# A change to a kernel

A Trainium2 kernel in Tile. Each change is traced through the code before it is run; then its result is given, and at the end why.

## The inputs

The reference program's inputs, by name, type and shape:

~~~text
x: float32 [4, 256, 56, 56]
L0_conv_w1: float32 [32, 256]
L0_conv_b1: float32 [32]
L0_conv_w2: float32 [32, 256]
L0_conv_b2: float32 [32]
L0_conv_w3: float32 [256, 256]
L0_conv_b3: float32 [256]
L0_conv_wp: float32 [2, 2]
L0_conv_bp: float32 [2]
L0_conv_bn1_g: float32 [34]
L0_conv_bn1_b: float32 [34]
L0_conv_bn1_m: float32 [34]
L0_conv_bn1_v: float32 [34]
L0_conv_cw1: float32 [32, 34]
L0_conv_bn2_g: float32 [32]
L0_conv_bn2_b: float32 [32]
L0_conv_bn2_m: float32 [32]
L0_conv_bn2_v: float32 [32]
L0_conv_cw2: float32 [32, 32]
L0_conv_cb2: float32 [32]
L1_attn_qkv_w: float32 [768, 256]
L1_attn_qkv_b: float32 [768]
L1_attn_proj_w: float32 [256, 256]
L1_attn_proj_b: float32 [256]
L1_ffn_attention_mask: float32 [8, 1, 1, 4096]
L1_ffn_wr: float32 [256, 1]
L1_ffn_br: float32 [1]
L1_ffn_w1: float32 [256, 1024]
L1_ffn_b1: float32 [1024]
L1_ffn_w2: float32 [1024, 256]
L1_ffn_b2: float32 [256]
~~~

## The kernel

This version passes the check below. Parts that the changes do not touch are left out, as marked.

~~~python
from contextlib import ExitStack
import concourse.bass as bass
import concourse.tile as tile
from concourse import mybir
from concourse._compat import with_exitstack
F32 = mybir.dt.float32
I32 = mybir.dt.int32
AF = mybir.ActivationFunctionType
ALU = mybir.AluOpType
AX = mybir.AxisListType
PSUM = bass.MemoryType.PSUM
DRAM = bass.MemoryType.DRAM
P = 128
NB = 4
C = 256
H = W = 56
HW = H * W
KS = 7
PAD = 3
KK = KS * KS
WP = W + 2 * PAD
REL = 32
SH = 8
BN_EPS = GN_EPS = 1e-5
LN_EPS = 1e-5
NH = 8
DH = 32
# ... lines 28 to 30 left out
TOPK = int(0.5 * HW) - 1
CH = 8 * W
NCH = HW // CH
NT = (HW + P - 1) // P
TB = 112
NTB = HW // TB
ROW_N = C + 4
SHIFTS = (28, 24, 20, 16, 12, 8, 4, 0)
COLS = (
# ... lines 40 to 46 left out
def view(t, offset, dims):
    return bass.AP(t.tensor, t.offset + offset, [list(t.ap[0])] + [list(d) for d in dims])
def bn_affine(nc, pool, par, n, eps, tag):
    s = pool.tile([n, 1], F32, tag=f"{tag}s", name=f"{tag}s")
    nc.scalar.activation(s, par[:, 3:4], AF.Sqrt, bias=eps)
    nc.vector.reciprocal(s, s)
    nc.vector.tensor_tensor(s, s, par[:, 0:1], ALU.mult)
    t = pool.tile([n, 1], F32, tag=f"{tag}t", name=f"{tag}t")
    nc.vector.tensor_tensor(t, s, par[:, 2:3], ALU.mult)
    nc.vector.tensor_tensor(t, par[:, 1:2], t, ALU.subtract)
    return s, t
ROW, COLUMN = 0, 1
SLOTS = (
    [(ki, 0, COLUMN, 4) for ki in range(KS)]
    + [(0, kj, ROW, 4) for kj in range(4, KS)]
# ... lines 62 to 93 stand in the diff
    dram = ctx.enter_context(tc.tile_pool(name="conv_dram", bufs=1, space=DRAM))
    x3d = dram.tile([NB, REL, NPL, PLANE], F32, name="x3d")
    a1d = dram.tile([NB, REL, HW], F32, name="a1d")
# ... lines 97 to 104 stand in the diff
    nc.scalar.dma_start(gavg, d["gavg"])
    w12 = const.tile([P, 2, 2 * REL], F32, name="w12")
    nc.scalar.dma_start(w12, d["w12T"].rearrange("(c p) o -> p c o", p=P))
    w3 = const.tile([P, 2, C], F32, name="w3")
    nc.scalar.dma_start(w3, d["w3T"].rearrange("(c p) o -> p c o", p=P))
    cw1 = const.tile([P, P], F32, name="cw1")
    nc.scalar.dma_start(cw1, d["cw1_diag"])
    cw1p = const.tile([8, P], F32, name="cw1p")
    nc.scalar.dma_start(cw1p, d["cw1_pos"])
    cw2 = const.tile([P, P], F32, name="cw2")
    nc.scalar.dma_start(cw2, d["cw2_diag"])
    turn = const.tile([P, 2, P], F32, name="turn")
    nc.scalar.dma_start(turn, d["turn"])
    same = const.tile([P, P], F32, name="same")
    nc.scalar.dma_start(same, d["same"])
    eps = const.tile([P, 1], F32, name="eps")
    nc.vector.memset(eps, GN_EPS)
# ... lines 122 to 145 stand in the diff
        mv = sp.tile([P, 2, 2], F32, tag="mv", name=f"mv{n}")
        ts = held.pop(("xa", n))
        for q in range(NCH):
            for c in range(2):
                ve.bn_stats(st[:, c, q], ts[q][:, c])
# ... lines 151 to 156 stand in the diff
        te.matmul(pm[:, 0:2], gavg, mv[:, :, 0], start=True, stop=True)
        yield
        gm = sp.tile([P, 2], F32, tag="gm", name=f"gm{n}")
        ve.tensor_copy(gm, pm[:, 0:2])
        dv = sp.tile([P, 2], F32, tag="dv", name=f"dv{n}")
        ve.tensor_tensor(dv, mv[:, :, 0], gm, ALU.subtract)
        ve.tensor_tensor(dv, dv, dv, ALU.mult)
        ve.tensor_tensor(dv, dv, mv[:, :, 1], ALU.add)
        pv = mm.tile([P, 512], F32, tag="mm", name=f"pv{n}")
        te.matmul(pv[:, 0:2], gavg, dv, start=True, stop=True)
        rs = sp.tile([P, 2], F32, tag="rs", name=f"rs{n}")
        se.activation(rs, pv[:, 0:2], AF.Sqrt, bias=eps)
        yield
        ve.reciprocal(rs, rs)
        sh = sp.tile([P, 2], F32, tag="sh", name=f"sh{n}")
        ve.scalar_tensor_tensor(sh, gm, -1.0, rs, ALU.mult, ALU.mult)
        held["norm", n] = sh, rs
# ... lines 174 to 196 stand in the diff
        less = pp.tile([8 * NS, 3 * FB4], F32, name="less")
# ... lines 198 to 206 stand in the diff
                at = b * FB4 + i * (W - PAD)
                src = bordersd[:, :, at : at + 1]
                nc.scalar.dma_start(
                    edge[:, b, :, :, i],
                    bass.AP(
                        src.tensor, src.offset,
# ... lines 213 to 245 stand in the diff
        f = slice(q * CH, (q + 1) * CH)
        at = f"{n}_{q}"
        t = held.pop(("xb", n, q))
        for c in range(2):
# ... lines 250 to 265 stand in the diff
        yield
        for g in range(2):
            pt = mm.tile([P, 512], F32, tag="mm", name=f"p3_{at}_{g}")
            for c in range(2):
                te.matmul(
                    pt[:, :CH], w3[:, c, g * P : (g + 1) * P], t[:, c],
                    start=c == 0, stop=c == 1,
# ... lines 273 to 343 stand in the diff
        return view(y[:pn], t * FB4 + PAD, [[W, (e - t) * RB], [1, INNER]])
# ... lines 345 to 357 stand in the diff
                a1[:pn].unsqueeze(1).to_broadcast([pn, m, RB, W]),
                bass.AP(
                    first.tensor, first.offset,
                    [list(first.ap[0]), [step, m], [WP, RB], [1, W]],
                ),
                ALU.subtract,
            )
        def bend(i):
            a, z = GROUPS[i]
            se.activation(y1[: size(a), a:z], y1[: size(a), a:z], AF.Relu)
        def hidden(t, e):
            p1 = p1s[t] = mm.tile([P, 512], F32, tag="mm", name=f"p1_{k}_{t}")
            n = (e - t) * RB * INNER
            te.matmul(
                p1[:, :n], cw1[: size(t)], inner(y1, t, e, size(t)),
                start=True, stop=border is None, skip_group_check=True,
            )
            if border is not None:
                te.matmul(
                    p1[:, :n], cw1p, inner(held.pop(("pos", k, t)), 0, e - t, 8),
                    start=False, stop=True, skip_group_check=True,
                )
# ... lines 380 to 388 stand in the diff
            t, e = HALVES[i]
            n = RB * 2 * PAD
            pn = size(t)
            be = p1s["placed", i] = yp.tile(
                [P, HALVES[0][1] * n], F32, tag="be", name=f"be_{k}_{i}", bufs=2
            )
            ve.scalar_tensor_tensor(
                be[:pn, : (e - t) * n], p1s.pop(("borders", i))[:pn, : (e - t) * n], s2[:pn],
                near[:pn, 1 if border is None else border, t * n : e * n],
                ALU.mult, ALU.add,
            )
        def bend_borders(i):
            t, e = HALVES[i]
            pn = size(t)
            n = RB * 2 * PAD
            se.activation(
                outer(y2, t, e, pn),
                p1s.pop(("placed", i))[:pn, : (e - t) * n].rearrange(
                    "p (r i w) -> p r i w", i=2, w=PAD
                ),
                AF.Relu,
            )
# ... lines 411 to 417 stand in the diff
        def bend_more(t, e):
            p1 = p1s.pop(t)
            n = RB * INNER
            for a in range(t, e):
                pn = size(a)
                se.activation(
                    inner(y2, a, a + 1, pn),
                    p1[:pn, (a - t) * n : (a - t + 1) * n].rearrange("p (h w) -> p h w", w=INNER),
                    AF.Relu, bias=tb[:pn, a : a + 1], scale=s2[:pn],
                )
        def logits(t, e):
            p2 = p2s[t] = mm.tile([P, 2, 256], F32, tag="mm", name=f"p2_{k}_{t}")
# ... lines 430 to 433 left out
        def keep(t, e):
# ... lines 435 to 440 left out
        for i in range(4):
            yield "differ", i, differ, (i,)
            yield "bend", i, bend, (i,)
# ... lines 444 to 447 left out
        for i, pair in enumerate(pairs):
            yield "load_pos", 2 * i, load_pos, pair
            yield "hidden", 2 * i, hidden, pair
            yield "bend_more", 2 * i, bend_more, pair
            yield "logits", 2 * i, logits, pair
            yield "keep", 2 * i, keep, pair
# ... lines 454 to 460 stand in the diff
        def largest(*parts):
            for t, i, n in parts:
                m = z[: size(t), i : i + n, :FB4]
                ve.tensor_tensor(m, lg[: size(t), t : t + n], m, ALU.max)
        def split():
            se.activation(other, z[:, 1, :FB4], AF.Identity)
        def join():
            ve.tensor_tensor(mx, other, z[:, 0, :FB4], ALU.max)
        def turned(i):
            te.matmul(z[:, 1, :FB4], turn[:, i], mx, start=True, stop=True)
        def over_turned(i):
            ve.tensor_tensor(z[:, 1, :FB4] if i else mx, mx, z[:, 1, :FB4], ALU.max)
        def lower(a, e):
            pn = size(a)
            ve.tensor_tensor(
                lg[:pn, a:e], lg[:pn, a:e],
                z[:pn, 1:2, :FB4].to_broadcast([pn, e - a, FB4]), ALU.subtract,
            )
# ... lines 479 to 502 stand in the diff
        yield "split", 0, split, ()
        yield "join", 0, join, ()
        for i in range(2):
            yield f"turned_{i}", 0, turned, (i,)
            yield f"over_{i}", 0, over_turned, (i,)
        for i, part in enumerate(((0, 5), (5, 10), (10, 13))):
            yield f"lower_{i}", 0, lower, part
            yield f"exp_{i}", 0, exponents, part
        yield "add_up_0", 0, add_up, (0, 4)
        yield "add_up_1", 0, add_up, (4, NS)
        yield "gather", 0, gather, ()
        yield "spread", 0, spread, ()
# ... lines 515 to 521 stand in the diff
            e = exp[t] = exps.tile([P, FB4], F32, tag="exp", name=f"exp_{k}_{t}")
# ... lines 523 to 534 stand in the diff
        def add(t):
            done.append(t)
            if len(done) == 1:
                held["acc", k] = accp.tile([P, 512], F32, tag="acc", name=f"acc_{k}")
            acc = held["acc", k]
            pr = made.pop(t)
            for j in range(4):
                te.matmul(
                    acc[j * REL : (j + 1) * REL, : 2 * FB4], same[: size(t), :REL],
                    pr[: size(t), 2 * j : 2 * j + 2], start=len(done) == 1,
                    stop=len(done) == NS, skip_group_check=True,
                )
        def divide():
            o = smp.tile([P, 2, FB4], F32, tag="o", name=f"o_{k}")
            ve.tensor_tensor(
                o, held.pop(("acc", k))[:, : 2 * FB4].rearrange("p (s f) -> p s f", s=2),
                held.pop(("rz", k)).unsqueeze(1).to_broadcast([P, 2, FB4]), ALU.mult,
            )
            held["o", k] = o
        def more():
            nc.gpsimd.tensor_tensor(xr, xr, held.pop(("o", k)), ALU.add)
        def store():
# ... lines 557 to 582 stand in the diff
            step, rank = AT[name]
            parts.setdefault(k * ROUND + step + late, []).append((rank, do, of))
# ... lines 585 to 595 stand in the diff
            if r - 1 in plan:
                n, q = plan[r - 1]
                if q < 0:
                    held["xa", n] = [load(n, q) for q in range(3)]
                else:
                    held["xb", n, q] = load(n, q)
        for make, first in ((relation, "differ"), (softmax, "begin"), (values, "weights")):
            k, off = divmod(step - AT[first][0], ROUND)
            if off == 0 and 0 <= k < nk:
                enter(k, make)
        for _, do, of in sorted(parts.pop(step, []), key=lambda p: p[0]):
            do(*of)
        side = [s for s in side if next(s, held) is not held]
    assert not parts and not side
class InOrder:
    def __init__(self, tc, engine):
        self.tc, self.engine = tc, engine
    def __getattr__(self, name):
        of = getattr(self.engine, name)
        return lambda *a, **k: self.tc.keep_in_program_order(of(*a, **k))
NP = DH * (DH - 1) // 2
NF = 512
# ... lines 618 to 624 stand in the diff
    tp = ctx.enter_context(tc.tile_pool(name="t", bufs=2))
    lnp = ctx.enter_context(tc.tile_pool(name="attn_ln", bufs=2))
    outp = ctx.enter_context(tc.tile_pool(name="attn_out", bufs=2))
    tkp = ctx.enter_context(tc.tile_pool(name="tokens", bufs=2))
    slp = ctx.enter_context(tc.tile_pool(name="select", bufs=1))
    mm = ctx.enter_context(tc.tile_pool(name="attn_mm", bufs=2, space=PSUM))
    accp = ctx.enter_context(tc.tile_pool(name="attn_acc", bufs=2, space=PSUM))
    sm = ctx.enter_context(tc.tile_pool(name="attn_sm", bufs=2, space=PSUM))
    inner = ctx.enter_context(ExitStack())
    xnp = inner.enter_context(tc.tile_pool(name="xn", bufs=2))
    kp = inner.enter_context(tc.tile_pool(name="k", bufs=3))
    php = inner.enter_context(tc.tile_pool(name="phi", bufs=2))
    cp = inner.enter_context(tc.tile_pool(name="coef", bufs=2))
    stp = inner.enter_context(tc.tile_pool(name="sums", bufs=1))
    qp = inner.enter_context(tc.tile_pool(name="q", bufs=2))
    ve, te, se, sy = (
        InOrder(tc, e) for e in (nc.vector, nc.tensor, nc.scalar, nc.sync)
    )
    par = const.tile([P, len(COLS)], F32, name="apar")
# ... lines 644 to 653 left out
    pairs = const.tile([P, NF], F32, name="pairs")
# ... lines 655 to 659 left out
    own = const.tile([P, 4, DH], F32, name="own")
# ... lines 661 to 665 left out
    mean_w = const.tile([P, P], F32, name="amean")
    nc.vector.memset(mean_w, 1.0 / C)
    eps = const.tile([P, 1], F32, name="aeps")
# ... lines 669 to 673 left out
    before = const.tile([TB, TB], F32, name="before")
# ... lines 675 to 688 left out
    xns, held, later = {}, {}, []
    def load(b, q, tag):
        t = tp.tile([P, 2, CH], F32, tag=tag, name=f"{tag}{b}_{q}")
        sy.dma_start(
            t, xs[b, :, q * CH : (q + 1) * CH].rearrange("(c p) f -> p c f", p=P)
        )
        return t
    def normalise(b, q):
        t = load(b, q, "t")
        yield
        p = sm.tile([P, 512], F32, tag="sm", name=f"mean_{b}_{q}")
        for c in range(2):
            te.matmul(p[:, :CH], mean_w, t[:, c], start=c == 0, stop=c == 1)
        xc = xns[b][:, :, q * CH : (q + 1) * CH]
        ve.tensor_tensor(xc, t, p[:, :CH].unsqueeze(1).to_broadcast([P, 2, CH]), ALU.subtract)
        sq = lnp.tile([P, 2, CH], F32, tag="sq", name=f"sq_{b}_{q}", bufs=1)
        se.activation(sq, xc, AF.Square)
        yield
        n = CH // 4
        p = sm.tile([P, 512], F32, tag="sm", name=f"var_{b}_{q}")
        for c in range(2):
            for j, r in enumerate(QUARTERS):
                te.matmul(
                    p[r, :n], mean_w[:, :DH], sq[:, c, j * n : (j + 1) * n],
                    start=c == 0, stop=c == 1, skip_group_check=True,
                )
        var = lnp.tile([P, n], F32, tag="var", name=f"var_{b}_{q}")
        ve.tensor_copy(var, p[:, :n])
        yield
        rs = lnp.tile([P, CH], F32, tag="rs", name=f"rs_{b}_{q}")
        r = lnp.tile([P, 4], F32, tag="dev", name=f"dev_{b}_{q}")
        sy.dma_start(
            r[:112],
            bass.AP(var.tensor, var.offset, [[var.ap[0][0] * DH, 4], [4, 28], [1, 4]]),
        )
        yield
        yield
        se.activation(r[:112], r[:112], AF.Sqrt, bias=eps[:112])
        yield
        ve.reciprocal(r[:112], r[:112])
        flat = dram.tile([1, CH], F32, tag="flat4", name=f"flat_{b}_{q}")
        sy.dma_start(flat.rearrange("r (a w) -> (r a) w", w=4), r[:112])
        sy.dma_start(rs, flat.to_broadcast([P, CH]))
        yield
        yield
        ve.tensor_tensor(xc, xc, rs.unsqueeze(1).to_broadcast([P, 2, CH]), ALU.mult)
    def keys(b, g):
        xn = xns[b]
        accs = accp.tile([P, 512], F32, tag="acc", name=f"accs_{b}_{g}")
        accq = accp.tile([P, 512], F32, tag="acc", name=f"accq_{b}_{g}")
        held["sums", b, g] = accs, accq
        vs, kts = {}, {}
        size = lambda m: min(P, HW - m * P)
# ... lines 742 to 763 left out
        def features(m):
            mn = size(m)
            kT = kts.pop(m)
            p = [
                mm.tile([P, 2, 512], F32, tag="mm", name=f"pf{i}_{b}_{g}_{m}") for i in range(2)
# ... lines 769 to 778 left out
        def add(m, phi):
            mn = size(m)
            v, ls = vs.pop(m), lss[m % NKV]
            first, last = m == 0, m == NT - 1
# ... lines 783 to 801 left out
        waiting = None
        for m in range(NT):
            phi = features(m)
            if waiting:
                add(*waiting)
# ... lines 807 to 812 left out
        add(*waiting)
    def coefficients(b, g):
        at = f"{b}_{g}"
# ... lines 816 to 822 left out
        line = cp.tile([P, 1], F32, tag="line", name=f"line_{at}")
# ... lines 824 to 875 left out
        gram, line = held["form", b, g]
# ... lines 877 to 895 left out
    def queries(b):
        def add(q, g, k, phi):
            cf, cd = held["coef", b, g]
            if k == 0:
                held["acc"] = accp.tile([P, 512], F32, tag="acc", name=f"acc_{b}_{q}_{g}")
            acc = held["acc"]
# ... lines 902 to 916 left out
        waiting = None
        for q in range(NCH):
            for g in range(2):
# ... lines 920 to 924 left out
                for k in range(FB):
                    qT = held["q", b, q][0]
                    p = [
                        mm.tile([P, 2, 512], F32, tag="mm", name=f"pg{k}{i}_{b}_{q}_{g}")
# ... lines 929 to 936 left out
                    for i in range(2):
                        se.activation(
                            phi[:, 2 * i : 2 * i + 2, :CH], p[i][:, :, :CH], AF.Square,
                            bias=unit[:, int(k == FB - 1) : int(k == FB - 1) + 1],
                        )
                    if waiting:
                        add(*waiting)
                    waiting = q, g, k, phi
                    yield
        add(*waiting)
    def divide(b, q, g, av):
# ... lines 948 to 968 left out
        for h, to in enumerate(QUARTERS):
# ... lines 970 to 977 left out
    def tokens_out(b, q, both):
        t = load(b, q, "tr")
        if q == 0:
            held["rows", b] = slp.tile([TB, NTB, ROW_N], F32, tag="rows", name=f"rows_{b}")
            held["w", b] = slp.tile([TB, NTB], F32, tag="w", name=f"w_{b}", bufs=2)
        rows = held["rows", b][:, q * 4 : q * 4 + 4]
# ... lines 984 to 1006 left out
        dev = tkp.tile([TB, 4], F32, tag="dev", name=f"devt_{b}_{q}")
# ... lines 1008 to 1035 left out
    def select(b):
        rows, w = held.pop(("rows", b)), held.pop(("w", b))
# ... lines 1038 to 1077 left out
            sums = slp.tile([NTB, TB], F32, tag="blocks", name=f"blocks{name}_{b}")
# ... lines 1079 to 1084 left out
        more, equal = small(NTB, "more"), small(NTB, "equal")
# ... lines 1086 to 1091 left out
        te.matmul(p, ones, per, start=True, stop=True)
# ... lines 1093 to 1108 left out
        to = small(NTB, "to", I32)
        ve.tensor_copy(to, place)
        ve.tensor_tensor(rows[:, :, C], w, more, ALU.mult)
        own_at = rows.bitcast(I32)[:, :, C + 1]
        ve.tensor_scalar(own_at, number, float(b * HW), None, ALU.add)
        yield
        for m in range(NTB):
            nc.gpsimd.indirect_dma_start(
                us[b], bass.IndirectOffsetOnAxis(ap=to[:, m : m + 1], axis=0), rows[:, m], None
            )
            if m % 2:
                yield
    def aside():
        later[:] = [s for s in later if next(s, held) is not held]
    def run(steps):
        for _ in steps:
# ... lines 1125 to 1135 stand in the diff
        for g in range(2):
            run(keys(b, g))
            later.append(coefficients(b, g))
            aside()
        later.append(project(b, 0))
        for _ in range(5):
            aside()
        run(queries(b))
    inner.close()
    fp = ctx.enter_context(tc.tile_pool(name="ffn", bufs=2))
    w1 = fp.tile([P, 2, FF], F32, name="w1", bufs=1)
    sy.dma_start(w1, d["ffn_w1"].rearrange("(c p) o -> p c o", p=P))
# ... lines 1148 to 1151 left out
    blocks = (TOPK + TB - 1) // TB
    parts = [(b, m, min(4, blocks - m)) for b in range(NB) for m in range(0, blocks, 4)]
    def fetch(i):
        b, m, k = parts[i]
        rows = fp.tile([TB, 4, ROW_N], F32, tag="rows", name=f"frows_{i}", bufs=3)
# ... lines 1157 to 1160 left out
    def turn(i):
        k = parts[i][2]
        rows = held["part", i]
        p = mm.tile([P, 2, 512], F32, tag="mm", name=f"ft_{i}")
# ... lines 1165 to 1173 left out
    def first(i):
# ... lines 1175 to 1178 left out
            p = mm.tile([P, 2, 512], F32, tag="mm", name=f"ph_{i}_{f}")
# ... lines 1180 to 1190 left out
    def second(i):
        k = parts[i][2]
        rows, h = held.pop(("part", i)), held.pop(("h", i))
# ... lines 1194 to 1200 left out
            p = accp.tile([P, 2, C], F32, tag="acc", name=f"py_{i}_{m}")
# ... lines 1202 to 1225 left out
    for i in range(len(parts) + 1):
        if i < len(parts):
            turn(i)
        if i:
            run(second(i - 1))
        if i + 2 < len(parts):
            while later and parts[i + 2][0] == NB - 1:
                aside()
            fetch(i + 2)
        if i < len(parts):
            run(first(i))
    while later:
        aside()
def tile_hybrid(tc: tile.TileContext, d, out: bass.AP):
# ... lines 1240 to 1247 stand in the diff
    n = np.arange(NP)
    eye = np.eye(DH, dtype=np.float32)
    pairs = np.zeros((DH, NF), np.float32)
    pairs[i, n] = pairs[j, n] = 1
# ... lines 1252 to 1257 left out
    rest_to[:DH, :NF] = -0.5 * pairs
# ... lines 1259 to 1263 left out
    own = np.zeros((P, 4, DH), np.float32)
    own[np.arange(P), np.arange(P) // DH] = 1
    return {
        "pairs": np.tile(pairs, (4, 1)),
# ... lines 1268 to 1273 left out
def layouts(inputs):
# ... lines 1275 to 1302 left out
        return np.pad(lin, PAD, mode="reflect")
    def places(i, j):
# ... lines 1305 to 1307 left out
    loc_from = np.zeros((NS, 4, 2, 3 * FB4), np.float32)
    for t, (ki, kj, way, taps) in enumerate(SLOTS):
# ... lines 1310 to 1312 left out
    cw1 = c("cw1")
    return {
# ... lines 1315 to 1324 left out
        "same": np.tile(np.eye(REL, dtype=np.float32), (4, 4)),
# ... lines 1326 to 1365 left out
~~~

## The check

Each version is built for the chip and then run in the instruction-level simulator with its race detector on. The run must end, and the outputs must be finite and agree with the reference within bounds. A version can fail by a data race, a semaphore race, a deadlock, NaN or inf, wrong values, a read of memory that it has not written, or a refusal by the build. The simulator fills memory that was never written with NaN and refuses most reads of bytes that still belong to an earlier tile. Tile gives a tile its slot at its first write; tiles of one tag take their slots in the order in which the code first writes them, while other ready work may be reordered; a deadlock over slots is found when the kernel is built.

## Change 1, to the kernel above

~~~diff
--- before.py
+++ after.py
@@ -62,32 +62,34 @@
     + [(ki, 4, COLUMN, 3) for ki in range(4, KS)]
 )
 NS = len(SLOTS)
+ORDER = [0, 1, 2, 3, 4, 5, 6, 10, 11, 12, 7, 8, 9]
 POOLS = [1, 3, 5, 7, 9]
-OURS = [t for t in range(NS) if t not in POOLS]
+OURS = [i for i in range(NS) if i not in POOLS]
 GROUPS = [(0, 4), (4, 7), (7, 10), (10, 13)]
 HALVES = [(0, 10), (10, 13)]
 INNER = W - 2 * PAD
 RB = 4
 ROUND = 14
+KEPT = 12
+RING = KEPT + 3
+QUADS = (H + 2 * PAD + 3) // 4
 FB4 = RB * W
 AT = {
-    "load_relation": (-14, 0), "load_values": (14, 0),
-    "differ": (-4, 9), "bend": (-2, 8), "load_pos": (-3, 0), "hidden": (0, 6),
-    "borders_0": (0, 9), "place_borders_0": (1, 5), "bend_borders_0": (2, 2),
-    "borders_1": (9, 7), "place_borders_1": (10, 5), "bend_borders_1": (11, 5),
-    "bend_more": (1, 6), "logits": (3, 5), "keep": (4, 5),
-    "begin": (16, 8), "largest_0": (17, 7), "largest_1": (19, 7), "split": (20, 7),
-    "join": (21, 7), "turned_0": (22, 1), "over_0": (22, 7), "turned_1": (23, 4),
-    "over_1": (23, 7), "lower_0": (23, 7), "exp_0": (24, 8), "lower_1": (25, 7),
-    "exp_1": (26, 8), "lower_2": (25, 7), "exp_2": (26, 8), "add_up_0": (26, 8),
-    "add_up_1": (27, 8), "gather": (28, 7), "spread": (29, 7), "invert": (29, 8),
-    "weights": (27, 2), "ours": (28, 3), "add_ours": (29, 4), "pools": (27, 3),
-    "add_pools": (30, 4), "divide": (42, 0), "more": (42, 0), "store": (46, 0),
+    "load_relation": (-13, 0), "load_first": (24, 0), "load_values": (29, 0), "differ": (-4, 7),
+    "bend": (3, 4), "load_pos": (0, 0), "hidden": (6, 5), "borders_0": (6, 4),
+    "place_borders_0": (7, 3), "bend_borders_0": (8, 3), "borders_1": (12, 4),
+    "place_borders_1": (13, 3), "bend_borders_1": (14, 3), "bend_more": (7, 5), "logits": (10, 3),
+    "keep": (10, 4), "begin": (23, 7), "largest_0": (24, 0), "largest_1": (26, 2), "split": (28, 4),
+    "join": (28, 8), "turned_0": (29, 8), "over_0": (30, 5), "turned_1": (30, 9), "over_1": (31, 3),
+    "lower_0": (31, 7), "exp_0": (32, 3), "lower_1": (33, 9), "exp_1": (34, 1), "lower_2": (33, 0),
+    "exp_2": (34, 1), "add_up_0": (34, 6), "add_up_1": (34, 7), "gather": (35, 0),
+    "spread": (35, 9), "invert": (36, 9), "weights": (32, 7), "ours": (34, 0), "add_ours": (35, 5),
+    "pools": (33, 2), "add_pools": (38, 1), "divide": (48, 9), "more": (49, 0), "store": (55, 6),
 }
 PLANE = WP * WP
 NPL = SH + 1
 @with_exitstack
-def conv_layer(ctx: ExitStack, tc: tile.TileContext, d, xs: bass.AP):
+def conv_layer(ctx: ExitStack, tc: tile.TileContext, d, xs: bass.AP, ln0: bass.AP):
     nc = tc.nc
     x = d["x"]
     const = ctx.enter_context(tc.tile_pool(name="conv_const", bufs=1))
@@ -97,8 +99,19 @@
     posd = dram.tile([8, NS, 3 * FB4], F32, name="posd")
     bordersd = dram.tile([8, NS, 3 * FB4], F32, name="bordersd")
     insided = dram.tile([8, NS], F32, name="insided")
+    ve, te, se, sy = (
+        InOrder(tc, e) for e in (nc.vector, nc.tensor, nc.scalar, nc.sync)
+    )
+    whole_image = lambda a, n: a[n].rearrange("(c p) f -> p c f", p=P)
+    chunk = lambda q: slice(q * CH, (q + 1) * CH)
+    opening = ctx.enter_context(ExitStack())
+    x0 = opening.enter_context(tc.tile_pool(name="first", bufs=1, side="right")).tile(
+        [P, 2, HW], F32, name="x0"
+    )
+    for q in range(NCH):
+        sy.dma_start(x0[:, :, chunk(q)], whole_image(x, 0)[:, :, chunk(q)])
     par = const.tile([P, len(COLS)], F32, name="par")
-    nc.sync.dma_start(par, d["par"])
+    nc.scalar.dma_start(par, d["par"])
     pposs = const.tile([8 * NS, 7], F32, name="pposs")
     nc.scalar.dma_start(pposs, d["par_pos"])
     gavg = const.tile([P, P], F32, name="gavg")
@@ -122,24 +135,20 @@
     col = lambda name: par[:, COL[name] : COL[name] + 1]
     s1, t1 = bn_affine(nc, const, par[:, 0:4], P, eps, "bn1")
     s2, t2 = bn_affine(nc, const, par[:, 4:8], P, eps, "bn2")
+    sp1, tp1 = bn_affine(nc, const, pposs, 8 * NS, eps[: 8 * NS], "bnp")
     sh12 = const.tile([P, 1], F32, name="sh12")
     nc.vector.tensor_scalar(sh12[:REL], s1[:REL], col("b1")[:REL], t1[:REL], ALU.mult, ALU.add)
     nc.vector.tensor_scalar(
         sh12[REL : 2 * REL], s1[REL : 2 * REL], col("b2")[REL : 2 * REL], None, ALU.mult
     )
-    mm = ctx.enter_context(tc.tile_pool(name="mm", bufs=3, space=PSUM))
+    mm = ctx.enter_context(tc.tile_pool(name="mm", bufs=4, space=PSUM))
     xqp = ctx.enter_context(tc.tile_pool(name="xq", bufs=3))
     sp = ctx.enter_context(tc.tile_pool(name="pre_small", bufs=2))
     stp = ctx.enter_context(tc.tile_pool(name="stag", bufs=1))
-    ve, te, se, sy = (
-        InOrder(tc, e) for e in (nc.vector, nc.tensor, nc.scalar, nc.sync)
-    )
     held = {}
     def load(n, q):
         t = xqp.tile([P, 2, CH], F32, tag="xq", name=f"xq{n}_{q}")
-        sy.dma_start(
-            t, x[n].rearrange("(c p) f -> p c f", p=P)[:, :, q * CH : (q + 1) * CH]
-        )
+        sy.dma_start(t, whole_image(x, n)[:, :, chunk(q)])
         return t
     def statistics(n):
         st = sp.tile([P, 2, NCH, 6], F32, tag="st", name=f"st{n}")
@@ -151,6 +160,7 @@
             if len(ts) < NCH:
                 ts.append(load(n, len(ts)))
             yield
+        yield
         for c in range(2):
             ve.bn_aggr(mv[:, c], st[:, c].rearrange("p q s -> p (q s)"))
         pm = mm.tile([P, 512], F32, tag="mm", name=f"pm{n}")
@@ -174,23 +184,27 @@
     def whole(steps):
         for _ in steps:
             pass
-    held["xa", 0] = [load(0, q) for q in range(3)]
+    held["xa", 0] = [x0[:, :, chunk(q)] for q in range(NCH)]
     tb = const.tile([P, NS], F32, name="tb")
     near = const.tile([P, 3, NS * RB * 2 * PAD], F32, name="near")
-    with tc.tile_pool(name="pos", bufs=1) as pp:
-        loc = pp.tile([8 * NS, 2, 2, 3 * FB4], F32, name="loc")
-        nc.scalar.dma_start(
-            loc[:, :, 0], d["loc_at"].unsqueeze(0).to_broadcast([8 * NS, 2, 3 * FB4])
-        )
-        for j in range(2):
-            nc.scalar.dma_start(loc[j * 4 * NS : (j + 1) * 4 * NS, :, 1], d["loc_from"])
+    pp = opening.enter_context(tc.tile_pool(name="pos", bufs=1))
+    loc = pp.tile([8 * NS, 2, 2, 3 * FB4], F32, name="loc")
+    nc.scalar.dma_start(
+        loc[:, :, 0], d["loc_at"].unsqueeze(0).to_broadcast([8 * NS, 2, 3 * FB4])
+    )
+    for j in range(2):
+        nc.scalar.dma_start(loc[j * 4 * NS : (j + 1) * 4 * NS, :, 1], d["loc_from"])
+    whole(statistics(0))
+    def positions():
         pl = pp.tile([8 * NS, 2, 3 * FB4], F32, name="pl")
         ve.tensor_scalar(pl, loc[:, 0], pposs[:, 4:5], None, ALU.mult)
+        yield
         ve.scalar_tensor_tensor(pl, loc[:, 1], pposs[:, 5:6], pl, ALU.mult, ALU.add)
+        yield
         ve.tensor_scalar(pl, pl, pposs[:, 6:7], None, ALU.add)
-        sp1, tp1 = bn_affine(nc, const, pposs, 8 * NS, eps[: 8 * NS], "bnp")
         cen = pp.tile([8 * NS, 3 * FB4], F32, name="cen")
         ve.tensor_tensor(cen, pl[:, 0], pl[:, 1], ALU.subtract)
+        yield
         se.activation(cen, cen, AF.Relu, bias=tp1, scale=sp1)
         inside = pp.tile([8 * NS, 1], F32, name="inside")
         ve.tensor_copy(inside, cen[:, FB4 + W // 2 : FB4 + W // 2 + 1])
@@ -198,9 +212,11 @@
         ve.tensor_scalar(less, cen, inside, None, ALU.subtract)
         for j in range(2):
             r = slice(j * 4 * NS, (j + 1) * 4 * NS)
+            nc.sync.dma_start(insided.rearrange("(g j) t -> j t g", j=2)[j], inside[r])
             nc.scalar.dma_start(bordersd.rearrange("(g j) t f -> j t g f", j=2)[j], cen[r])
-            nc.scalar.dma_start(posd.rearrange("(g j) t f -> j t g f", j=2)[j], less[r])
-            nc.scalar.dma_start(insided.rearrange("(g j) t -> j t g", j=2)[j], inside[r])
+            nc.sync.dma_start(posd.rearrange("(g j) t f -> j t g f", j=2)[j], less[r])
+        at8 = pp.tile([8, NS], F32, name="at8")
+        nc.sync.dma_start(at8, insided)
         edge = pp.tile([8, 3, NS, RB, 2, PAD], F32, name="edge")
         for b in range(3):
             for i in range(2):
@@ -213,33 +229,19 @@
                         [list(src.ap[0]), list(src.ap[1]), [W, RB], [1, PAD]],
                     ),
                 )
-        at8 = pp.tile([8, NS], F32, name="at8")
-        nc.scalar.dma_start(at8, insided)
-        whole(statistics(0))
+        for _ in range(10):
+            yield
         pt = mm.tile([P, 512], F32, tag="mm", name="pinside")
         te.matmul(pt[:, :NS], cw1p, at8, start=True, stop=True)
         ve.tensor_scalar(tb, pt[:, :NS], s2, t2, ALU.mult, ALU.add)
+        n = NS * RB * 2 * PAD
         for b in range(3):
             pt = mm.tile([P, 512], F32, tag="mm", name=f"pnear{b}")
-            n = NS * RB * 2 * PAD
             te.matmul(
                 pt[:, :n], cw1p, edge[:, b].rearrange("p t h i w -> p (t h i w)"),
                 start=True, stop=True,
             )
             ve.tensor_scalar(near[:, b], pt[:, :n], s2, t2, ALU.mult, ALU.add)
-    ap = ctx.enter_context(tc.tile_pool(name="a12", bufs=3))
-    x3p = ctx.enter_context(tc.tile_pool(name="x3", bufs=2))
-    xrp = ctx.enter_context(tc.tile_pool(name="xr", bufs=3))
-    lp = ctx.enter_context(tc.tile_pool(name="logits", bufs=3))
-    yp = ctx.enter_context(tc.tile_pool(name="y", bufs=2))
-    prod = ctx.enter_context(tc.tile_pool(name="prod", bufs=4))
-    smp = ctx.enter_context(tc.tile_pool(name="soft", bufs=2))
-    exps = ctx.enter_context(tc.tile_pool(name="exps", bufs=2, space=PSUM))
-    accp = ctx.enter_context(tc.tile_pool(name="acc", bufs=1, space=PSUM))
-    zp = ctx.enter_context(tc.tile_pool(name="z", bufs=1, space=PSUM))
-    y1 = yp.tile([P, NS, FB4], F32, name="y1", bufs=1)
-    y2 = yp.tile([P, NS, FB4], F32, name="y2", bufs=1)
-    blocks = [(n, b) for n in range(NB) for b in range(H // RB)]
     second = slice(REL, 2 * REL)
     def planes(n, q):
         sh, rs = held["norm", n]
@@ -250,16 +252,21 @@
             se.activation(
                 t[:, c], t[:, c], AF.Identity, bias=sh[:, c : c + 1], scale=rs[:, c : c + 1]
             )
+        issue = [sy, se] if n == 0 and q < 2 else [sy]
         yield
         pt = mm.tile([P, 512], F32, tag="mm", name=f"p12_{at}")
         for c in range(2):
             te.matmul(pt[: 2 * REL, :CH], w12[:, c], t[:, c], start=c == 0, stop=c == 1)
         yield
-        a1 = stp.tile([REL, CH], F32, tag="a1s", name=f"a1s{at}")
+        pool = pp if (n, q) == (0, 1) else stp
+        a1 = pool.tile([REL, CH], F32, tag="a1s", name=f"a1s{at}")
         se.activation(a1, pt[:REL, :CH], AF.Identity, bias=sh12[:REL], scale=s1[:REL])
-        stag = stp.tile([P, 3, 8, WP], F32, tag="stag", name=f"stag{at}")
+        over, under = PAD * (q == 0), PAD * (q == NCH - 1)
+        n_rows = over + 8 + under
+        stag = pool.tile([P, 3, 8 + PAD, WP], F32, tag="stag", name=f"stag{at}")
+        own = slice(over, over + 8)
         se.activation(
-            stag[second, 2, :, PAD : PAD + W],
+            stag[second, 2, own, PAD : PAD + W],
             pt[second, :CH].rearrange("p (h w) -> p h w", w=W),
             AF.Identity, bias=sh12[second], scale=s1[second],
         )
@@ -273,71 +280,125 @@
                 )
             yield
             ve.tensor_scalar(
-                stag[:, g, :, PAD : PAD + W],
+                stag[:, g, own, PAD : PAD + W],
                 pt[:, :CH].rearrange("p (h w) -> p h w", w=W),
                 col(f"b3_{g}"), None, ALU.add,
             )
-        rows = stag[:, :2].rearrange("p a h w -> p (a h) w")
-        for r in (rows, stag[second, 2]):
+        for r in (stag[:, :2], stag[second, 2:]):
             for i in range(PAD):
                 for to, of in ((i, 2 * PAD - i), (WP - 1 - i, WP - 1 - 2 * PAD + i)):
-                    se.activation(r[:, :, to : to + 1], r[:, :, of : of + 1], AF.Identity)
+                    se.activation(
+                        r[:, :, own, to : to + 1], r[:, :, own, of : of + 1], AF.Identity
+                    )
+            for i in range(over):
+                se.activation(r[:, :, i], r[:, :, 2 * PAD - i], AF.Identity)
+            for i in range(under):
+                se.activation(r[:, :, 8 + i], r[:, :, 6 - i], AF.Identity)
             yield
-        yield
-        sy.dma_start(a1d[n, :, f], a1)
-        places = [(slice(0, 8), slice(PAD + 8 * q, PAD + 8 * q + 8))]
-        for i in range(1, PAD + 1):
-            if q == 0:
-                places.append((slice(i, i + 1), slice(PAD - i, PAD - i + 1)))
-            if q == NCH - 1:
-                places.append((slice(7 - i, 8 - i), slice(PAD + H - 1 + i, PAD + H + i)))
-        to_planes = x3d[n].rearrange("l s (h w) -> l s h w", w=WP)
-        for of, to in places:
-            for g in range(2):
-                sy.dma_start(
-                    to_planes[:, 4 * g : 4 * g + 4, to].rearrange("l s h w -> s l (h w)"),
-                    stag[:, g, of].rearrange("p h w -> p (h w)"),
-                )
-            sy.dma_start(to_planes[:, SH, to], stag[second, 2, of])
+        for _ in range(1 if n == 0 and q < 2 else 3):
+            yield
+        at = (PAD + 8 * q - over) * WP
+        to = x3d[n, :, :, at : at + n_rows * WP]
+        pairs = [
+            (to[:, SH], stag[second, 2, :n_rows].rearrange("p h w -> p (h w)")),
+            (a1d[n, :, f], a1),
+        ]
+        for g in range(2):
+            pairs.append((
+                to[:, 4 * g : 4 * g + 4].rearrange("l s f -> s l f"),
+                stag[:, g, :n_rows].rearrange("p h w -> p (h w)"),
+            ))
+        for i, (to, of) in enumerate(pairs):
+            issue[i % len(issue)].dma_start(to, of)
+    for q in range(2):
+        held["xb", 0, q] = x0[:, :, chunk(q)]
+    starts = [planes(0, 0), planes(0, 1), positions()]
+    while starts:
+        starts = [s for s in starts if next(s, held) is not held]
+    opening.close()
+    ap = ctx.enter_context(tc.tile_pool(name="a12", bufs=2))
+    x3p = ctx.enter_context(tc.tile_pool(name="x3", bufs=2))
+    xrp = ctx.enter_context(tc.tile_pool(name="xr", bufs=3))
+    lp = ctx.enter_context(tc.tile_pool(name="logits", bufs=3))
+    yp = ctx.enter_context(tc.tile_pool(name="y", bufs=2))
+    prod = ctx.enter_context(tc.tile_pool(name="prod", bufs=4))
+    smp = ctx.enter_context(tc.tile_pool(name="soft", bufs=2))
+    lnp = ctx.enter_context(tc.tile_pool(name="ln0", bufs=1))
+    mean_w = const.tile([P, P], F32, name="mean_w")
+    nc.vector.memset(mean_w, 1.0 / C)
+    lneps = const.tile([P, 1], F32, name="lneps")
+    nc.vector.memset(lneps, LN_EPS)
+    exps = ctx.enter_context(tc.tile_pool(name="exps", bufs=2, space=PSUM))
+    accp = ctx.enter_context(tc.tile_pool(name="acc", bufs=1, space=PSUM))
+    zp = ctx.enter_context(tc.tile_pool(name="z", bufs=1, space=PSUM))
+    y1s = [yp.tile([P, NS, FB4], F32, name=f"y1_{i}", bufs=1) for i in range(2)]
+    y2 = yp.tile([P, NS, FB4], F32, name="y2", bufs=1)
+    xc = x3p.tile([P, SH, RING, WP], F32, name="xc", bufs=1)
+    ac = ap.tile([P, 1, RING, WP], F32, name="ac", bufs=1)
+    blocks = [(n, b) for n in range(NB) for b in range(H // RB)]
     quarters = lambda a, n, j: a[n].rearrange("(l j s) f -> j l s f", j=4, s=2)[j]
-    def shifted(n, b, c, w, which):
-        for way, t, rows in ((COLUMN, c, RB + 2 * PAD), (ROW, w, RB)):
+    def rows_kept(n, quads, ring, which, issue):
+        todo, quads = [], list(quads)
+        while quads:
+            at = (QUADS * n + quads[0]) * 4 % KEPT
+            m = min(len(quads), (KEPT - at) // 4)
+            rows = min(4 * m, WP - 4 * quads[0])
+            todo.append((at, 4 * quads[0], rows))
+            quads = quads[m:]
+        for at, r, rows in list(todo):
+            if at == 0:
+                todo.append((KEPT, r, min(rows, RING - KEPT)))
+        for at, r, rows in todo:
             for g in range(4):
-                off = b * RB * WP + (g * WP if way == ROW else g)
-                size = rows * WP - (0 if way == ROW else g)
-                sy.dma_start(
-                    t[g * REL : (g + 1) * REL].rearrange("p s h w -> p s (h w)")[:, :, :size],
-                    x3d[n, :, which, off : off + size],
-                )
-    def patch(c, w, t, which):
+                size = rows * WP - g
+                issue[g % len(issue)].dma_start(
+                    ring[g * REL : (g + 1) * REL].rearrange("p s h w -> p s (h w)")[
+                        :, :, at * WP : at * WP + size
+                    ],
+                    x3d[n, :, which, r * WP + g : r * WP + g + size],
+                )
+    def rows_shifted(n, b, w, which, issue):
+        for g in range(4):
+            off = (b * RB + g) * WP
+            issue[g % len(issue)].dma_start(
+                w[g * REL : (g + 1) * REL].rearrange("p s h w -> p s (h w)"),
+                x3d[n, :, which, off : off + RB * WP],
+            )
+    def patch(k, ring, w, t, which):
         ki, kj, way, taps = SLOTS[t]
-        a = w if way == ROW else c
-        r = 0 if way == ROW else ki
+        n, b = blocks[k]
+        a = w if way == ROW else ring
+        r = 0 if way == ROW else (4 * (QUADS * n + b) + ki) % KEPT
         return a[: taps * REL, which, r : r + RB, kj : kj + W]
+    def load_first(k):
+        n, b = blocks[k]
+        rows_kept(n, [b + 2 if b else 0], xc, slice(0, SH), [sy])
     def load_values(k):
         n, b = blocks[k]
-        xc = x3p.tile([P, SH, RB + 2 * PAD, WP], F32, tag="xc", name=f"xc_{k}")
+        if b == 0:
+            rows_kept(n, (1, 2), xc, slice(0, SH), [sy])
         xw = x3p.tile([P, SH, RB, WP], F32, tag="xw", name=f"xw_{k}")
-        shifted(n, b, xc, xw, slice(0, SH))
+        rows_shifted(n, b, xw, slice(0, SH), [sy])
         xr = xrp.tile([P, 2, FB4], F32, tag="xr", name=f"xr_{k}")
         for j in range(4):
             sy.dma_start(
                 xr[j * REL : (j + 1) * REL],
                 quarters(x, n, j)[:, :, b * FB4 : (b + 1) * FB4],
             )
-        held["x", k] = xc, xw, xr
+        held["x", k] = xw, xr
     def load_relation(k):
         n, b = blocks[k]
-        ac = ap.tile([P, 1, RB + 2 * PAD, WP], F32, tag="ac", name=f"ac_{k}")
-        aw = ap.tile([P, 1, RB, WP], F32, tag="aw", name=f"aw_{k}")
-        shifted(n, b, ac, aw, slice(SH, NPL))
+        issue = [sy, se] if k == 0 else [sy]
         a1 = ap.tile([P, RB, W], F32, tag="a1", name=f"a1_{k}")
         src = a1d[n, :, b * FB4 : (b + 1) * FB4]
-        sy.dma_start(
+        issue[-1].dma_start(
             a1.rearrange("p h w -> p (h w)"),
             bass.AP(src.tensor, src.offset, [[0, 4], [HW, REL], [1, FB4]]),
         )
-        held["a", k] = ac, aw, a1
+        rows_kept(n, [b + 2] if b else range(3), ac, slice(SH, NPL), issue)
+        aw = ap.tile([P, 1, RB, WP], F32, tag="aw", name=f"aw_{k}")
+        rows_shifted(n, b, aw, slice(SH, NPL), issue)
+        held["a", k] = aw, a1
     size = lambda t: SLOTS[t][3] * REL
     pairs = [(t, min(t + 2, NS)) for t in range(0, NS, 2)]
     def inner(y, t, e, pn):
@@ -345,13 +406,14 @@
     def outer(y, t, e, pn):
         return view(y[:pn], t * FB4, [[W, (e - t) * RB], [W - PAD, 2], [1, PAD]])
     def relation(k):
-        ac, aw, a1 = held.pop(("a", k))
+        aw, a1 = held.pop(("a", k))
         border = {0: 0, H // RB - 1: 2}.get(blocks[k][1])
+        y1 = y1s[k % 2]
         p1s, p2s = {}, {}
         def differ(i):
             a, z = GROUPS[i]
             m, pn = z - a, size(a)
-            first = patch(ac, aw, a, 0)
+            first = patch(k, ac, aw, a, 0)
             step = 1 if SLOTS[a][2] == ROW else WP
             nc.gpsimd.tensor_tensor(
                 y1[:pn, a:z].rearrange("p t (h w) -> p t h w", w=W),
@@ -380,9 +442,8 @@
         def borders(i):
             t, e = HALVES[i]
             p1 = p1s["borders", i] = mm.tile([P, 512], F32, tag="mm", name=f"pb_{k}_{i}")
-            n = RB * 2 * PAD
             te.matmul(
-                p1[:, : (e - t) * n], cw1[: size(t)], outer(y1, t, e, size(t)),
+                p1[:, : (e - t) * RB * 2 * PAD], cw1[: size(t)], outer(y1, t, e, size(t)),
                 start=True, stop=True,
             )
         def place_borders(i):
@@ -411,7 +472,7 @@
         def load_pos(t, e):
             if border is not None:
                 pos = yp.tile([8, 2, FB4], F32, tag="pos", name=f"pos_{k}_{t}", bufs=3)
-                sy.dma_start(
+                se.dma_start(
                     pos[:, : e - t], posd[:, t:e, border * FB4 : (border + 1) * FB4]
                 )
                 held["pos", k, t] = pos
@@ -454,7 +515,7 @@
     def softmax(k):
         lg = held["lg", k]
         z = zp.tile([P, 2, 256], F32, tag="z", name=f"z_{k}")
-        mx = smp.tile([P, FB4], F32, tag="mx", name=f"mx_{k}")
+        mx = smp.tile([P, FB4], F32, tag="mx", name=f"mx_{k}", bufs=1)
         other = smp.tile([P, FB4], F32, tag="other", name=f"other_{k}", bufs=1)
         def begin():
             se.activation(z[:, :, :FB4], lg[:, 0:2], AF.Identity)
@@ -479,24 +540,22 @@
         def exponents(a, e):
             se.activation(lg[: size(a), a:e], lg[: size(a), a:e], AF.Exp)
         def add_up(a, e):
-            if a == 0:
-                held["zz", k] = zp.tile([P, 2, 256], F32, tag="zz", name=f"zz_{k}")
             for t in range(a, e):
                 j = t % 4
                 te.matmul(
-                    held["zz", k][j * REL : (j + 1) * REL, 0, :FB4], same[: size(t), :REL],
+                    z[j * REL : (j + 1) * REL, 0, :FB4], same[: size(t), :REL],
                     lg[: size(t), t], start=t < 4, stop=t + 4 >= NS, skip_group_check=True,
                 )
         def gather():
-            zs = held["zs", k] = smp.tile([P, FB4], F32, tag="zs", name=f"zs_{k}")
-            se.activation(zs, held["zz", k][:, 0, :FB4], AF.Identity)
+            zs = held["zs", k] = smp.tile([P, FB4], F32, tag="zs", name=f"zs_{k}", bufs=1)
+            se.activation(zs, z[:, 0, :FB4], AF.Identity)
         def spread():
             te.matmul(
-                held["zz", k][:, 1, :FB4], same, held.pop(("zs", k)), start=True, stop=True
+                z[:, 1, :FB4], same, held.pop(("zs", k)), start=True, stop=True
             )
         def invert():
             rz = held["rz", k] = smp.tile([P, FB4], F32, tag="rz", name=f"rz_{k}")
-            ve.reciprocal(rz, held.pop(("zz", k))[:, 1, :FB4])
+            ve.reciprocal(rz, z[:, 1, :FB4])
         yield "begin", 0, begin, ()
         yield "largest_0", 0, largest, ((2, 0, 2), (4, 0, 2), (6, 0, 2))
         yield "largest_1", 0, largest, ((8, 0, 2), (10, 0, 2), (12, 1, 1))
@@ -515,7 +574,7 @@
         yield "invert", 0, invert, ()
     def values(k):
         n, b = blocks[k]
-        xc, xw, xr = held.pop(("x", k))
+        xw, xr = held.pop(("x", k))
         lg = held.pop(("lg", k))
         exp, made, done = {}, {}, []
         def weights(t):
@@ -523,12 +582,12 @@
             se.activation(e[: size(t)], lg[: size(t), t], AF.Identity)
         def product(t):
             pn = size(t)
-            ours = t in OURS
+            ours = ORDER.index(t) in OURS
             w = exp.pop(t)[:pn] if ours else lg[:pn, t]
             pr = made[t] = prod.tile([P, SH, FB4], F32, tag="pr", name=f"pr_{k}_{t}")
             (ve if ours else nc.gpsimd).tensor_tensor(
                 pr[:pn].rearrange("p s (h w) -> p s h w", w=W),
-                patch(xc, xw, t, slice(0, SH)),
+                patch(k, xc, xw, t, slice(0, SH)),
                 w.rearrange("p (h w) -> p h w", w=W).unsqueeze(1).to_broadcast([pn, SH, RB, W]),
                 ALU.mult,
             )
@@ -557,26 +616,55 @@
             f = slice(b * FB4, (b + 1) * FB4)
             for j in range(4):
                 sy.dma_start(quarters(xs, n, j)[:, :, f], xr[j * REL : (j + 1) * REL])
-        for i, t in enumerate(OURS):
-            yield "weights", OURS[i - 1] + 1 if i else 0, weights, (t,)
-            yield "ours", t, product, (t,)
-            yield "add_ours", t, add, (t,)
-        for t in POOLS:
-            yield "pools", t, product, (t,)
-            yield "add_pools", t, add, (t,)
+        for i, at in enumerate(OURS):
+            of = (ORDER[at],)
+            yield "weights", OURS[i - 1] + 1 if i else 0, weights, of
+            yield "ours", at, product, of
+            yield "add_ours", at, add, of
+        for at in POOLS:
+            of = (ORDER[at],)
+            yield "pools", at, product, of
+            yield "add_pools", at, add, of
         yield "divide", 0, divide, ()
         yield "more", 0, more, ()
         yield "store", 0, store, ()
-    for q in range(2):
-        held["xb", 0, q] = load(0, q)
-    for q in range(2):
-        whole(planes(0, q))
-    held["xb", 0, 2] = load(0, 2)
+    def ready(q):
+        t = lnp.tile([P, 2, CH], F32, tag="t", name=f"lt_{q}")
+        sy.dma_start(t, whole_image(xs, 0)[:, :, chunk(q)])
+        for _ in range(4):
+            yield
+        p = mm.tile([P, 512], F32, tag="mm", name=f"lmean_{q}")
+        for c in range(2):
+            te.matmul(p[:, :CH], mean_w, t[:, c], start=c == 0, stop=c == 1)
+        yield
+        for c in range(2):
+            ve.tensor_tensor(t[:, c], t[:, c], p[:, :CH], ALU.subtract)
+        yield
+        dev = lnp.tile([P, CH], F32, tag="dev", name=f"ldev_{q}")
+        se.activation(dev, t[:, 0], AF.Square)
+        sq = lnp.tile([P, CH], F32, tag="sq", name=f"lsq_{q}")
+        se.activation(sq, t[:, 1], AF.Square)
+        yield
+        p = mm.tile([P, 512], F32, tag="mm", name=f"lvar_{q}")
+        for c, a in enumerate((dev, sq)):
+            te.matmul(p[:, :CH], mean_w, a, start=c == 0, stop=c == 1)
+        yield
+        se.activation(dev, p[:, :CH], AF.Sqrt, bias=lneps)
+        yield
+        for i in range(4):
+            r = slice(i * CH // 4, (i + 1) * CH // 4)
+            ve.reciprocal(dev[:, r], dev[:, r])
+            yield
+        nc.gpsimd.tensor_tensor(t, t, dev.unsqueeze(1).to_broadcast([P, 2, CH]), ALU.mult)
+        yield
+        yield
+        sy.dma_start(ln0.rearrange("(c p) f -> p c f", p=P)[:, :, chunk(q)], t)
     nk = len(blocks)
     plan = {q - 4: (0, q) for q in range(2, NCH)}
     for n in range(1, NB):
         first = max((n - 1) * (H // RB), NCH - 4)
         plan.update({first + 1 + q: (n, q) for q in range(-1, NCH)})
+    layer_norm = {2 * q + 8: q for q in range(NCH)}
     parts = {}
     def enter(k, make):
         for name, late, do, of in make(k):
@@ -585,11 +673,16 @@
     side = []
     for step in range(-ROUND, nk * ROUND + AT["store"][0] + 1):
         r, at = divmod(step, ROUND)
-        for name, do in (("load_relation", load_relation), ("load_values", load_values)):
+        for name, do in (
+            ("load_relation", load_relation), ("load_first", load_first),
+            ("load_values", load_values),
+        ):
             k, off = divmod(step - AT[name][0], ROUND)
             if off == 0 and 0 <= k < nk:
                 do(k)
         if at == 0:
+            if r in layer_norm:
+                side.append(ready(layer_norm[r]))
             if r - 2 in plan:
                 n, q = plan[r - 2]
                 side.append(statistics(n) if q < 0 else planes(n, q))
@@ -618,7 +711,9 @@
 FB = NF // P
 LS = 2 * DH + 1
 @with_exitstack
-def attn_ffn_layers(ctx: ExitStack, tc: tile.TileContext, d, xs: bass.AP, us, out: bass.AP):
+def attn_ffn_layers(
+    ctx: ExitStack, tc: tile.TileContext, d, xs: bass.AP, ln0: bass.AP, us, out: bass.AP
+):
     nc = tc.nc
     const = ctx.enter_context(tc.tile_pool(name="attn_const", bufs=1))
     dram = ctx.enter_context(tc.tile_pool(name="attn_dram", bufs=3, space=DRAM))
@@ -1125,11 +1220,8 @@
             aside()
     xns[0] = xnp.tile([P, 2, HW], F32, tag="xn", name="xn_0")
     for q in range(NCH):
-        later.append(normalise(0, q))
-        for _ in range(2):
-            aside()
-    while later:
-        aside()
+        f = slice(q * CH, (q + 1) * CH)
+        sy.dma_start(xns[0][:, :, f], ln0.rearrange("(c p) f -> p c f", p=P)[:, :, f])
     for b in range(NB):
         if b + 1 < NB:
             xns[b + 1] = xnp.tile([P, 2, HW], F32, tag="xn", name=f"xn_{b + 1}")
@@ -1240,8 +1332,9 @@
     with tc.tile_pool(name="scratch", bufs=1, space=DRAM) as dram:
         xs = dram.tile([NB, C, HW], F32, name="xs")
         us = [dram.tile([HW, ROW_N], F32, name=f"us{b}") for b in range(NB)]
-        conv_layer(tc, d, xs)
-        attn_ffn_layers(tc, d, xs, us, out)
+        ln0 = dram.tile([C, HW], F32, name="ln0")
+        conv_layer(tc, d, xs, ln0)
+        attn_ffn_layers(tc, d, xs, ln0, us, out)
 def pair_constants():
     import numpy as np
     i, j = np.triu_indices(DH, 1)
~~~

### Trace

1. The diff, hunk by hunk.
 - Constants: `ORDER`, `KEPT = 12`, `RING = 15`, `QUADS = 16`, a new `AT` schedule.
 - Opening: `x0` in a right-side pool, the engine wrappers made earlier, `mm` from 3 to 4 buffers.
 - `statistics`: one more yield, first image from `x0`. `positions` becomes a generator in pool `pos`.
 - `planes`: `stag` grows to 11 rows and pads itself, with four DMAs instead of many.
 - Pools: two `y1`, single rings `xc` and `ac`, new `ln0`.
 - `rows_kept`, `rows_shifted`, `patch`, `load_first`: the ring.
 - `softmax`: tag `zz` goes, its sums live in `z`. `values`: order by `ORDER`.
 - `ready` writes DRAM `ln0`; the attention layer reads it in place of `normalise(0, q)`.

2. Opening. Statistics read all seven chunks `x0[:, :, chunk(q)]` after their DMAs. `planes(0,0)` and `planes(0,1)` then rewrite chunks 0 and 1 in place, after the statistics. `while starts` exhausts all three generators before `opening.close()`, so nothing uses `loc`, `edge` or `x0` afterwards. `insided`, `bordersd` and `posd` are written before their readers in program order. Closed.

3. `stag`. For q=0, `over=3`: rows 3..10 are the data, rows 0..2 copy rows 6..4, and the DMA covers padded rows 0..10. For q=3, rows 27..34. For q=6, rows 8..10 copy 6..4, and the range is 51..61, eleven rows of 62. Columns are filled before row copies, so every sent byte is written. Copies keep input and output on the same partitions.

4. Is x3d written, in program order, before the ring loads it? A later `planes` call issues its DMAs on the 11th `next`: one yield after the normalisation, one after `p12`, one before `g`, two in `g`, two in padding, three more. `planes(0,2)` starts at step 0, so step 10. Block 2 needs row 19, chunk 2's first, at 28-13=15. For block 2j the load is at 28j-13 against 14j-4, which holds for j>=1. Block 0 needs rows 0..11, chunks 0 and 1, made in the opening. Image 1's last chunk goes out at 178; its first block loads at 183.

5. Ring contents. Block b uses padded rows 4b..4b+9, quads b, b+1, b+2: three quads, 12 rows. `patch` gives r at most 11, so rows 11..14, inside 15. `differ` on slots 0..3 from r=8 reaches row 14; slots 4..6 reach 13 at most. Rows 12..14 duplicate rows 0..2 through `todo.append((KEPT, r, min(rows, RING - KEPT)))`. Image 1 starts at 64%12=4: two quads, then quad 2 at 0 with its duplicate. The last quad has 62-60=2 rows, and block 13 reads only to row 61. The unwritten tail is the last g columns of a run; group 3 misses 59..61, but four-tap column slots read columns 0..55 and three-tap slots use groups 0..2 to column 59. No unwritten byte is read.

6. Does a load in program order overwrite rows that earlier products still need? For `ac`, `differ` of k-1 ends at 14k-15, and the load is at 14k-13. For `xc`, `load_first` at 14k+24 replaces the quad read only by ki 0..3, positions 0..3. Their last products of block k-1 are at 14k+22 (`ours` 20+2, `pools` 19+3). At an image change `load_values` at 14k+29 replaces the other two quads, whose last readers are positions 8 and 9 at 14k+28. Positions 10..12 are ROW slots 7..9 and read `xw`. That is why `ORDER` moves slots 10..12 ahead. Tile then adds the waits for reads already issued.

7. `z` shared with the sums. `lower` ends by 33; `add_up_0` is (34,6) after `exp_2` (34,1). `start=t<4` sets each quadrant's group once, and no other starting matmul reaches the bank before `gather` at (35,0); `spread` follows at (35,9) with other columns. The Trainium skill's PSUM page says a starting matmul clears bits over bank and quadrant but not data; here the sums are complete and copied. `invert` at 36 precedes the next `begin` at 37.

8. PSUM: 4+2+1+1=8 banks. `mm` liveness: at offset 4 hidden, `lmean` and one `p3` tile coexist; at offset 6 logits, borders and hidden; never above four.

9. `prod` has four slots. Step 34: positions 0, 1; step 36: 2, 3; step 38: 4, 5 while 1 and 3 still wait for `add_pools` at 39 and 41. Positions 0 and 2 were consumed at 35 and 37, so four are live. Step 42 holds 5, 7, 8, 9; step 45 holds 7, 9, 10, 11. Even if position 5 took position 1's slot, the matmul it waits for needs no later product. `exps`: writes 32,33,35,37,39,41,43,44 against reads 34,36,38,40,42,44,45,46; at 44 the read ranks 0 and the write 7.

10. `pos` now loads on ScalarE's queue with three slots. The fourth load, (6,0), waits for `hidden` 0 at (6,5). Does that matmul need a later ScalarE instruction? It needs `bend(0)` at step 3; `borders_0` before it needs bends 0..2, steps 3..5; the previous block's logits need `bend_more` from step 3. At 8, 10 and 12 hidden needs bends 0, 1, 2, and `borders_1` needs `bend(3)` at step 6, all earlier. No cycle.

11. `lg` has three slots: written from 14k+10, last read by step 44, reused at 52. `xw` is reused at 57 after 46; `xr` at 71 after the store at 55. The accumulator's last adds are at 47, `divide` at 48, next start at 49.

12. Space in the main phase, tiles padded to 32 bytes: const about 10912, xq 10752, pre_small 1024, stag 9984, a12 7520, x3 45632, xr 5376, logits 34944 (taking `lg` as NS by FB4), y 42240, prod 28672, soft 8064, ln0 7168: 212288. The Trainium skill's SBUF page leaves about 208 KiB, about 212800. It fits by about 500 bytes; the allocation of `lg` is left out.

13. `ready(q)` starts at 28q+112; the blocks of chunk q store by 28q+69. It finishes in 16 steps, under 28, so its single-buffered tiles turn over. GpSimd touches only SBUF there. All seven `ln0` chunks are written before `xns[0]` loads them, and mean, variance and reciprocal match `normalise`.

14. Weighing: no certain fault was found. The riskiest access is the `xc` overwrite under running products, closed by `load_first` at 24 against positions 0..3 ending at 22. The residual risk is the tight SBUF total. The forecast is that it passes.

Verdict before the run: it passes the check (chance of passing: 80 in 100).

### Result

The version passed the check.

## Why change 1 passed

A near version deadlocked:

~~~text
DeadlockException: Deadlock detected!
Tile pos_0_4_393 (needed by I-394, InstDMACopy from kernel.py::708) is waiting for a slot of tag 'pos' of pool 'y' (bufs=2); all of that tag's slots are held by pos_0_0_361, pos_0_2_383.
If the tiles on a line above must be live at the same time, raise bufs= for their tag or give some of them another tag.
  line 1455, in kernel: with tile.TileContext(nc) as tc:
~~~

From that version to this one:

~~~diff
--- before.py
+++ after.py
@@ -472,5 +472,5 @@
         def load_pos(t, e):
             if border is not None:
-                pos = yp.tile([8, 2, FB4], F32, tag="pos", name=f"pos_{k}_{t}", bufs=2)
+                pos = yp.tile([8, 2, FB4], F32, tag="pos", name=f"pos_{k}_{t}", bufs=3)
                 se.dma_start(
                     pos[:, : e - t], posd[:, t:e, border * FB4 : (border + 1) * FB4]
@@ -516,5 +516,5 @@
         lg = held["lg", k]
         z = zp.tile([P, 2, 256], F32, tag="z", name=f"z_{k}")
-        mx = smp.tile([P, FB4], F32, tag="mx", name=f"mx_{k}")
+        mx = smp.tile([P, FB4], F32, tag="mx", name=f"mx_{k}", bufs=1)
         other = smp.tile([P, FB4], F32, tag="other", name=f"other_{k}", bufs=1)
         def begin():
@@ -548,5 +548,5 @@
                 )
         def gather():
-            zs = held["zs", k] = smp.tile([P, FB4], F32, tag="zs", name=f"zs_{k}")
+            zs = held["zs", k] = smp.tile([P, FB4], F32, tag="zs", name=f"zs_{k}", bufs=1)
             se.activation(zs, z[:, 0, :FB4], AF.Identity)
         def spread():
~~~

The narrow place is `load_pos`, which the change moves from `sy` to `se`, a queue kept in program order with the ReLUs. Loads for a border block come at steps 0, 2, 4, 6 and so on, rank 0. Each slot is freed by its `hidden`, the first at `"hidden": (6, 5)`.

On TensorE, `"borders_0": (6, 4)` comes ahead of that `hidden`, and it reads `y1` slots 0 to 9, so it needs `bend` 0, 1 and 2, issued at steps 3, 4 and 5 with rank 4.

With `bufs=2` the third load, at step 4 rank 0, stands on ScalarE before `bend(1)` and `bend(2)`. It waits for `hidden`, which stands behind `borders_0`, which waits for those bends: a cycle. The message agrees: `pos_0_4_393` waits while `pos_0_0_361` and `pos_0_2_383` hold both slots. The order through `borders_0` is read from the code; the message names only the slots.

With `bufs=3` the first load that must wait is the fourth, at step 6 rank 0, after all three bends. The rule comes from the code and the message: a load that waits for a slot must not precede, on an in-order queue, work that the freeing of the slot needs. In the earlier kernel the load sat on `sy`, where no ReLU stood behind it in the same queue.

On a chip. No chip run of this version is shown, and a pass in the simulator leaves that open.

The trace in hindsight. Step 10 decided it: it found the fourth load waiting for `hidden`, put `borders_0` before it, and placed the bends at steps 3 to 5, ahead of step 6. That is the chain the near version breaks with one slot fewer. Recounted, the ring rows, the 11th `next`, the `prod` and `exps` turns and the sum 212288 hold. Step 12 rests on left-out lines: it says so for `lg`, and the width of `par` also depends on the left-out `COLS`. The result settles its space doubt, since the build accepted the kernel.

To carry over. When a DMA with rotating slots moves onto a compute engine's in-order queue, find the first load that must wait for a slot and check that everything on that queue that its releasing instruction needs, directly or through what precedes that instruction on its own queue, was issued before the load.
